# A change to a kernel

A Trainium2 kernel in Tile for eight cores. Each change is traced through the code before it is run; then its result is given, and at the end why.

## The inputs

From the reference program:

~~~python
kernel_name = 'mk_vit_tower_cls_d1_tok_img4096_r4_869221'
~~~

The reference program's inputs, by name, type and shape, before any split over the cores:

~~~text
x: bfloat16 [32, 128, 64, 2]
cls_tok: bfloat16 [1, 1, 1024]
L0_tok_log_dt: bfloat16 [128]
L0_tok_B: bfloat16 [128, 64, 2]
L0_tok_inv_A_real: bfloat16 [128, 64]
L0_tok_A_imag: bfloat16 [128, 64]
L0_attn_Wq: bfloat16 [1024, 1024]
L0_attn_Wk: bfloat16 [256, 1024]
L0_attn_Wv: bfloat16 [256, 1024]
L0_attn_Wo: bfloat16 [1024, 1024]
L0_ffn_w: bfloat16 [1024, 1024]
L0_ffn_b: bfloat16 [1024]
~~~

## The kernel

This version passes the check below. Parts that the changes do not touch are left out, as marked.

~~~python
import math
import ml_dtypes
import numpy as np
import concourse.bass as bass
from concourse import mybir
BF = mybir.dt.bfloat16
F32 = mybir.dt.float32
ALU = mybir.AluOpType
ACTF = mybir.ActivationFunctionType
AX = mybir.AxisListType
ALL = ("core_a", "core_b", "hbm")
G8 = [list(range(8))]
MAGIC = 12582912.0
TWO_PI = 6.2831845
NEG = -1.0e30
LV = [float(i) for i in range(16)] + [16.0 * i for i in range(8)] + [128.0 * i for i in range(8)] + [1.0]
NL = len(LV)
def input_shard_spec():
    return {
        "x": (None, ALL, None, None),
        "L0_tok_log_dt": (ALL,),
        "L0_tok_B": (ALL, None, None),
# ... lines 23 to 30 left out
def _rope_tables():
    DH = 32
# ... lines 33 to 43 left out
    return np.tile(np.cos(emb), (4, 1)), np.tile(np.sin(emb), (4, 1))
def _constants():
# ... lines 46 to 48 left out
    R = np.zeros((128, 128), np.float32)
# ... lines 50 to 73 left out
def kernel(tc, ins, outs):
# ... lines 75 to 79 left out
    V, S, T, P, Y = nc.vector, nc.scalar, nc.tensor, nc.gpsimd, nc.sync
    mm = T.matmul
    with tc.sbuf_pool(name="sb", bufs=1) as sb, tc.sbuf_pool(name="wk", bufs=2) as wk, \
            tc.sbuf_pool(name="rawp", bufs=3) as rawp, \
            tc.psum_pool(name="ps", bufs=2) as ps:
        def acc(name, dt=F32, n=512, p=128, tag="m"):
            return ps.tile([p, n], dt, name=name, tag=tag, bufs={"t": 5, "m": 3}[tag])
        prm = sb.tile([16, 256], BF, name="prm")
        ldt = sb.tile([128, 16], BF, name="ldt")
        c1 = sb.tile([128, 256], BF, name="c1")
        xs = sb.tile([128, 4, 128], BF, name="xs")
        wa = sb.tile([128, 1024], BF, name="wa", tag="wa")
        wb = sb.tile([64, 1024], BF, name="wb")
        with tc.manual_schedule(engines={mybir.EngineType.Activation}):
# ... lines 94 to 101 left out
        idn = c1[:, 0:128]
# ... lines 103 to 105 left out
        wo = sb.tile([128, 1024], BF, name="wo", tag="wo")
        Y.dma_start(out=wo[:], in_=ins["L0_attn_Wo"][:, :])
        wf = sb.tile([128, 1024], BF, name="wf", tag="wf")
        Y.dma_start(out=wf[:], in_=ins["L0_ffn_w"][:, :])
        cb = sb.tile([128, 10 * 128], BF, name="cb")
        Y.dma_start(out=cb[:], in_=cb_d[:, :])
        cls = sb.tile([1, 1024], BF, name="cls")
        Y.dma_start(out=cls[:], in_=ins["cls_tok"][0, :, :])
        bB = sb.tile([128, 1024], BF, name="bB")
        Y.dma_start(out=bB[:], in_=ins["L0_ffn_b"][:].rearrange("(o f) -> o f", o=1).broadcast_to([128, 1024]))
        def cbk(i):
            return cb[:, i * 128:(i + 1) * 128]
        COS, SIN, ROT, VM, BD, SEL, MEAN = cbk(0), cbk(1), cbk(2), [cbk(3), cbk(4)], [cbk(5), cbk(6)], [cbk(7), cbk(8)], cbk(9)
        SGN, HPI, NMAG, ONE, EPS = (cf[:, 40 + i:41 + i] for i in range(5))
        sw = sb.tile([128, 48, 32], BF, name="sw")
        rw = sb.tile([128, 48, 8, 32], BF, name="rw")
        ro = sb.tile([128, 8, 8, 128], BF, name="ro")
        rf = sb.tile([128, 8, 8, 128], BF, name="rf")
        sh = sb.tile([128, 8, 512], BF, name="sh", tag="B8")
        rh = sb.tile([128, 8, 512], BF, name="rh")
        og = [nc.dram_tensor(f"ogd{b}", [8, 128, 512], BF) for b in range(2)]
        ol = [sb.tile([128, 8, 512], BF, name=f"ol{i}") for i in range(3)]
        with tc.collective(replica_groups=G8, shared_outs=[rw[:], ro[:], rf[:], rh[:]] + [o_[:, :, :] for o_ in og] + [o_[:] for o_ in ol], sems=14) as cc:
# ... lines 129 to 133 left out
            par = sb.tile([128, 64], F32, name="par")
# ... lines 135 to 142 left out
            wac = sb.tile([128, 1024], BF, name="wac", tag="w2a")
            wbc = sb.tile([64, 1024], BF, name="wbc", tag="w2b")
            rs = sb.tile([128, 2], F32, name="rs")
            def rowsum(i, src, dst, n):
                S.activation(dst[:], src[:], ACTF.Identity, accum_out=rs[0:n, i:i + 1])
            def centre(i, src, dst, n):
                P.tensor_scalar(rs[0:n, i:i + 1], rs[0:n, i:i + 1], -1.0 / 1024.0, None, op0=ALU.mult)
                V.tensor_scalar(dst[:], src[:], rs[0:n, i:i + 1], None, op0=ALU.add)
            with tc.manual_schedule(engines={mybir.EngineType.Activation, mybir.EngineType.DVE}):
                dt_t = sb.tile([128, 16], F32, name="dt_t")
                S.activation(dt_t[:], ldt[:], ACTF.Exp)
                eA = sb.tile([128, 16], F32, name="eA")
                S.activation(eA[:], par[:, 0:16], ACTF.Exp)
                rowsum(1, wb, wbc, 64)
                a_re = sb.tile([128, 16], F32, name="a_re")
                V.scalar_tensor_tensor(a_re[:], eA[:], -1.0, dt_t[:], op0=ALU.mult, op1=ALU.mult)
                fq = sb.tile([128, 16], F32, name="fq")
                V.scalar_tensor_tensor(fq[:], Aim, 1.0 / (2.0 * math.pi), dt_t[:], op0=ALU.mult, op1=ALU.mult)
                Lb = cf[:, 0:NL].unsqueeze(1).broadcast_to([128, 16, NL])
                yt = wk.tile([128, 16, NL], F32, name="yt", tag="scs")
                V.tensor_tensor(yt[:], fq[:].unsqueeze(2).broadcast_to([128, 16, NL]), Lb, op=ALU.mult)
                rt = wk.tile([128, 16, NL], F32, name="rt", tag="ri")
                V.tensor_scalar(rt[:], yt[:], MAGIC, MAGIC, op0=ALU.add, op1=ALU.subtract)
                V.tensor_tensor(yt[:], yt[:], rt[:], op=ALU.subtract)
                ab = wk.tile([128, 16, NL], F32, name="ab", tag="scs")
                V.scalar_tensor_tensor(ab[:], yt[:], -1.0, yt[:], op0=ALU.mult, op1=ALU.max)
                CT = sb.tile([128, 16, 32], BF, name="CT", tag="CT")
                CQ = sb.tile([128, 16, 32], BF, name="CQ", tag="CQ")
                V.tensor_scalar(CT[:], cps[:].rearrange("p (c h) -> p h c", h=16), SGN, None, op0=ALU.mult)
                V.tensor_scalar(CQ[:], cqs[:].rearrange("p (c h) -> p h c", h=16), -1.0, None, op0=ALU.mult)
                ar = wk.tile([128, 16, NL], F32, name="ar", tag="ri")
                P.tensor_tensor(ar[:], a_re[:].unsqueeze(2).broadcast_to([128, 16, NL]), Lb, op=ALU.mult)
                E = wk.tile([128, 16, NL], F32, name="E", tag="xq")
                S.activation(E[:], ar[:], ACTF.Exp)
                Pt = sb.tile([128, 16, 16], F32, name="Pt")
                Qt = sb.tile([128, 16, 16], F32, name="Qt")
                Rt = sb.tile([128, 16, 17], F32, name="Rt")
                It = sb.tile([128, 16, 17], F32, name="It")
                lo, hi = slice(0, 64), slice(64, 128)
                S.activation(Rt[:], ab[:, :, 16:33], ACTF.Sin, bias=HPI, scale=-TWO_PI)
                S.activation(It[:], yt[:, :, 16:33], ACTF.Sin, scale=TWO_PI)
                S.activation(Pt[lo], ab[lo, :, 0:16], ACTF.Sin, bias=cf[lo, 41:42], scale=-TWO_PI)
                S.activation(Pt[hi], yt[hi, :, 0:16], ACTF.Sin, scale=TWO_PI)
                S.activation(Qt[lo], yt[lo, :, 0:16], ACTF.Sin, scale=-TWO_PI)
                last_sin = S.activation(Qt[hi], ab[hi, :, 0:16], ACTF.Sin, bias=cf[hi, 41:42], scale=-TWO_PI)
                Rm = sb.tile([128, 16, 17], F32, name="Rm")
                Im = sb.tile([128, 16, 17], F32, name="Im")
                V.tensor_tensor(Rm[:], Rt[:], E[:, :, 16:33], op=ALU.mult)
                V.tensor_tensor(Im[:], It[:], E[:, :, 16:33], op=ALU.mult)
                Pm = sb.tile([128, 16, 16], BF, name="Pm")
                Qm = sb.tile([128, 16, 16], BF, name="Qm")
                P.tensor_tensor(Pm[:], Pt[:], E[:, :, 0:16], op=ALU.mult)
                P.tensor_tensor(Qm[:], Qt[:], E[:, :, 0:16], op=ALU.mult)
                def sm(name):
                    return sb.tile([128, 16], F32, name=name)
# ... lines 198 to 219 left out
                def bc8(t):
                    return t[:].unsqueeze(2).broadcast_to([128, 16, 8])
                v1, v2, v3, v4, Vr, Vi = (sb.tile([128, 16, 8], F32, name=f"v{i}") for i in range(6))
# ... lines 223 to 238 left out
            for i in range(4):
                us = slice(12 * i, 12 * i + 12)
                cc.remote_dma_broadcast_einops(rw[:, us], sw[:, us], remote_sem=sem[0], repeat="R p u d -> S p u R d")
            cc.wait_inc(sem[0], 64, acquire=[rw[:]])
            Re = wk.tile([128, 16, 8, 16], BF, name="Re", tag="hs")
            Ie = wk.tile([128, 16, 8, 16], BF, name="Ie", tag="hs")
            V2 = wk.tile([128, 16, 128], BF, name="V2", tag="xc", bufs=1)
            for g in range(4):
# ... lines 247 to 249 left out
                Vre = wk.tile([128, 4, 8, 32], BF, name="Vre", tag="ctx")
                Vie = wk.tile([128, 4, 8, 32], BF, name="Vie", tag="ri")
# ... lines 252 to 255 left out
                t1 = wk.tile([128, 4, 8, 16], BF, name="t1", tag="raw")
                t2 = wk.tile([128, 4, 8, 16], BF, name="t2", tag="tc")
# ... lines 258 to 260 left out
                X = sb.tile([128, 4, 8, 32], BF, name="X", tag=f"A8_{g}")
                t3 = wk.tile([128, 4, 8, 32], BF, name="t3", tag="ob")
                t4 = wk.tile([128, 4, 8, 32], BF, name="t4", tag="xT")
# ... lines 264 to 266 left out
                for hp in range(2):
                    kp = ps.tile([128, 512], F32, name="kp", tag="t", bufs=5)
# ... lines 269 to 278 left out
                if g > 0:
                    fs = slice(0 if g == 1 else 128 * g, 128 * (g + 1))
                    k = [None, 1, 12, 13][g]
                    cc.remote_dma_broadcast_einops(rh[:, :, fs], sh[:, :, fs], remote_sem=sem[k], rearrange="R p S f -> S p R f")
                    cc.wait_inc(sem[k], 16, acquire=[rh[:, :, fs]])
            def after(ins_, prev):
                tc.add_manual_dep(ins_.ins, prev.ins.name, mybir.DependencyInfo(mybir.DependencyClass.NoSync, mybir.DependencyReason.DATA), reason="order")
                return ins_
            ld = S.preload_act_table_set("natural_log_exp_and_others")
            after(ld, last_ssm)
            tc.add_manual_dep(ld.ins, last_sin.ins.name, mybir.DependencyInfo(mybir.DependencyClass.NoSync, mybir.DependencyReason.DATA), reason="table")
            state = {"ld": ld}
            def act(*a, **k):
                r = S.activation(*a, **k)
                if state["ld"] is not None:
                    tc.add_manual_dep(r.ins, state["ld"].ins.name, mybir.DependencyInfo(mybir.DependencyClass.NoSync, mybir.DependencyReason.DATA), reason="table")
                return r
            so = wk.tile([128, 8, 128], BF, name="so", tag="ob")
            sf = wk.tile([128, 8, 128], BF, name="sf", tag="ob")
            def out_weights(src, snd, rcv, sm_i, perm):
                if not perm:
                    am = sb.tile([128, 3], F32, name="wam")
                    after(V.tensor_reduce(am[:, 0:1], wf[:], axis=AX.X, op=ALU.max, apply_absolute_value=True), last_dve)
                    V.tensor_scalar(am[:, 1:2], am[:, 0:1], 1.0 / 127.0, 1e-8, op0=ALU.mult, op1=ALU.max)
                    V.reciprocal(am[:, 2:3], am[:, 1:2])
                    wq1 = wk.tile([128, 1024], F32, name="wq1", tag="xc", bufs=1)
                    V.tensor_scalar(wq1[:], wf[:], am[:, 2:3], 127.0, op0=ALU.mult, op1=ALU.min)
                    V.tensor_scalar(wq1[:], wq1[:], -128.0, MAGIC, op0=ALU.max, op1=ALU.add)
                    wfq = sb.tile([128, 1024], BF, name="wfq", tag="w2b")
                    V.tensor_scalar(wfq[:], wq1[:], -MAGIC, am[:, 1:2], op0=ALU.add, op1=ALU.mult)
                    src = wfq
                else:
                    wop = sb.tile([128, 2, 4, 4, 32], BF, name="wop", tag="w2a")
                    wv = wo[:].rearrange("p (j a g d) -> p j a g d", j=2, a=4, g=4)
                    for j in range(2):
                        P.tensor_copy(wop[:, j], wv[:, j].rearrange("p a g d -> p g a d"))
                    src = wop[:].rearrange("p j g a d -> p (j g a d)")
                tp = acc(f"two{sm_i}", BF, 1024)
                for k in range(8):
                    s_ap = src[:, k * 128:k * 128 + 128]
                    T.transpose(tp[:, k * 128:k * 128 + 128], s_ap, idn)
                after(S.copy(snd[:].rearrange("p k f -> p (k f)"), tp[:]), last_ssm)
                cc.remote_dma_broadcast_einops(rcv[:], snd[:], remote_sem=sem[sm_i], repeat="R p k f -> S p R k f")
                cc.wait_inc(sem[sm_i], 16, acquire=[rcv[:]])
            out_weights(wo, so, ro, 2, True)
            def row_stats(src_halves, p, nm):
                st = wk.tile([128, 2, 6], F32, name=f"st{nm}", tag="st")
                for i, s_ in enumerate(src_halves):
                    V.bn_stats(st[0:p, i], s_)
                mv = wk.tile([128, 2], F32, name=f"mv{nm}", tag="mv")
                V.bn_aggr(mv[0:p], st[0:p].rearrange("p a b -> p (a b)"))
                rstd = wk.tile([128, 2], F32, name=f"rstd{nm}", tag="rstd")
                act(rstd[0:p, 0:1], mv[0:p, 1:2], ACTF.Ln, bias=cf[0:p, 44:45])
                act(rstd[0:p, 1:2], rstd[0:p, 0:1], ACTF.Exp, scale=-0.5)
                return mv[0:p, 0:1], rstd[0:p, 1:2]
            class Ffn:
                def __init__(self, p, nm):
                    self.p, self.nm, self.bias = p, nm, []
                def wo(self, lhs_o, res, i):
                    p, nm = self.p, self.nm
                    if i == 0:
                        self.hp = []
                    hp_ = acc(f"h1{nm}{i}")
                    self.hp.append(hp_)
                    for n_, l in enumerate(lhs_o):
                        mm(hp_[0:p], l, ro[:, 4 * i:4 * i + 4, n_, :], start=(n_ == 0), stop=(n_ == 7))
                        if n_ == 0:
                            res(hp_, i)
                def quant(self, bias_rows):
                    p, nm, hp_ = self.p, self.nm, self.hp
                    h1 = self.h1 = wk.tile([128, 1024], F32, name=f"hs{nm}", tag="hs")
                    for i in range(2):
                        act(h1[:, 512 * i:512 * i + 512], hp_[i][:], ACTF.Identity)
                    mu, rsd = row_stats([hp_[0][:], hp_[1][:]], p, nm)
                    xc = wk.tile([128, 1024], F32, name=f"xc{nm}", tag="xc", bufs=1)
                    V.tensor_scalar(xc[:], h1[:], mu, None, op0=ALU.subtract)
                    sc = self.sc = wk.tile([128, 4], F32, name=f"sc{nm}", tag="sc")
                    V.tensor_reduce(sc[0:p, 0:1], xc[0:p], axis=AX.X, op=ALU.max, apply_absolute_value=True)
                    V.tensor_scalar(sc[0:p, 0:1], sc[0:p, 0:1], rsd, 1.0 / 127.0, op0=ALU.mult, op1=ALU.mult)
                    V.tensor_scalar(sc[0:p, 1:2], sc[0:p, 0:1], 1e-8, None, op0=ALU.max)
                    V.reciprocal(sc[0:p, 2:3], sc[0:p, 1:2])
                    V.tensor_tensor(sc[0:p, 3:4], sc[0:p, 2:3], rsd, op=ALU.mult)
                    xq = self.xq = wk.tile([128, 1024], BF, name=f"xq{nm}", tag="xq")
                    for i in range(2):
                        hsl = slice(512 * i, 512 * i + 512)
                        V.tensor_scalar(xc[0:p, hsl], xc[0:p, hsl], sc[0:p, 3:4], 127.0, op0=ALU.mult, op1=ALU.min)
                        self.qlast = V.tensor_scalar(xc[0:p, hsl], xc[0:p, hsl], -128.0, MAGIC, op0=ALU.max, op1=ALU.add)
                        act(xq[0:p, hsl], xc[0:p, hsl], ACTF.Identity, bias=cf[0:p, 42:43])
                def tq(self):
                    p, nm, xq = self.p, self.nm, self.xq
                    xT = self.xT = wk.tile([128, 8, 128], BF, name=f"xT{nm}", tag="xT")
                    for i in range(2):
                        hsl = slice(512 * i, 512 * i + 512)
                        self.bias.append(V.tensor_tensor(self.h1[:, hsl], self.h1[:, hsl], bB[:, hsl], op=ALU.add))
                    tc.add_manual_dep(self.bias[0].ins, self.qlast.ins.name, mybir.DependencyInfo(mybir.DependencyClass.NoSync, mybir.DependencyReason.DATA), reason="order")
                    for i in range(2):
                        tq = acc(f"tq{nm}{i}", BF, 1024)
                        for k in range(4):
                            kk = 4 * i + k
                            T.transpose(tq[:, k * 128:k * 128 + 128], xq[:, kk * 128:kk * 128 + 128], idn)
                        if i == 0:
                            act(xT[:, 0:4].rearrange("p k f -> p (k f)"), tq[:, 0:512], ACTF.Identity)
                        else:
                            V.tensor_copy(xT[:, 4:8].rearrange("p k f -> p (k f)"), tq[:, 0:512])
                def f(self, out_t, i):
                    p, nm = self.p, self.nm
                    hsl = slice(512 * i, 512 * i + 512)
                    fp_ = acc(f"fp{nm}{i}")
                    for k in range(8):
                        mm(fp_[0:p], self.xT[:, k, 0:p], rf[:, 4 * i:4 * i + 4, k, :], start=(k == 0), stop=(k == 7))
                    V.scalar_tensor_tensor(out_t[0:p, hsl], fp_[0:p], self.sc[0:p, 1:2], self.h1[0:p, hsl], op0=ALU.mult, op1=ALU.add)
            hv = rh[:].rearrange("p r (h l b) -> p (r h) l b", l=8, b=4)
            cosr = sb.tile([128, 4, 128], BF, name="cosr", tag="CT")
            sinr = sb.tile([128, 4, 128], BF, name="sinr", tag="CQ")
            rc = sb.tile([128, 4], F32, name="rc")
            sqs = []
            for i in range(4):
                q_ = sb.tile([128, 128, 2, 4], BF, name="sq", tag=f"A8_{i}")
                sqs.append(q_)
                h_ = hv[:, :, 2 * i:2 * i + 2, :].rearrange("p t l b -> p t (l b)")
                o_ = q_[:].rearrange("p t l b -> p t (l b)")
                if i % 2 == 0:
                    V.tensor_tensor(o_, h_, h_, op=ALU.mult)
                else:
                    act(o_, h_, ACTF.Square)
            rstd = sb.tile([128, 512], F32, name="rstd1", tag="wa")
            def stats():
                mean_ps, msq_ps = acc("meanp", tag="t"), acc("msqp", tag="t")
                for l in range(8):
                    mm(mean_ps[:], MEAN, hv[:, :, l, :].rearrange("p t b -> p b t"), start=(l == 0), stop=(l == 7))
                for l in range(8):
                    mm(msq_ps[:], MEAN, sqs[l // 2][:, :, l % 2, :].rearrange("p t b -> p b t"), start=(l == 0), stop=(l == 7))
                m2 = wk.tile([128, 512], F32, name="m2", tag="scs")
                act(m2[:], mean_ps[:], ACTF.Square)
                var = wk.tile([128, 512], F32, name="var", tag="scs")
                V.scalar_tensor_tensor(var[:], m2[:], -1.0, msq_ps[:], op0=ALU.mult, op1=ALU.add)
                V.tensor_scalar(var[:], var[:], 0.0, 1e-5, op0=ALU.max, op1=ALU.add)
                act(m2[:], var[:], ACTF.Ln)
                act(rstd[:], m2[:], ACTF.Exp, scale=-0.5)
                r3 = rstd[:].rearrange("p (b t) -> p b t", b=4)
                V.tensor_tensor(cosr[:], r3, COS.unsqueeze(1).broadcast_to([128, 4, 128]), op=ALU.mult)
                V.tensor_tensor(sinr[:], r3, SIN.unsqueeze(1).broadcast_to([128, 4, 128]), op=ALU.mult)
            def rcols():
                rc_ps = acc("rcps", tag="t")
                for b in range(4):
                    mm(rc_ps[:, b:b + 1], rstd[0:1, b * 128:b * 128 + 128], cf[0:1, 43:44], start=True, stop=True)
                V.tensor_copy(rc[:], rc_ps[:, 0:4])
            Qs = sb.tile([128, 8, 512], BF, name="Qs", tag="B8")
            Ks = sb.tile([128, 2, 512], BF, name="Ks", tag="wo")
            Vs = sb.tile([128, 4, 256], BF, name="Vs", tag="wf")
            RAW = {}
            def bsl(b):
                return slice(b * 128, b * 128 + 128)
            def wq_(k, u, j):
                return rw[:, 6 * k + u, 4 * j:4 * j + 4, :].rearrange("p a d -> p (a d)")
            def proj(b, grp):
                units = [(g, grp) for g in range(4)] if grp < 2 else [(4, 0), (4, 1)]
                n = 128 * len(units)
                pq = acc(f"pq{grp}")
                for i, (u, j) in enumerate(units):
                    for k in range(8):
                        mm(pq[:, i * 128:i * 128 + 128], wq_(k, u, j), hv[:, :, k, b], start=(k == 0), stop=(k == 7))
                raw = rawp.tile([128, 512], BF, name=f"raw{grp}", tag="raw")
                act(raw[:, 0:n], pq[:, 0:n], ACTF.Identity)
                RAW[b, grp] = raw
            def rope(b, grp):
                m = 4 if grp < 2 else 2
                n = 128 * m
                raw = RAW[b, grp]
                dst = Qs[:, 4 * grp:4 * grp + 4, bsl(b)] if grp < 2 else Ks[:, :, bsl(b)]
                pr = acc(f"pr{grp}")
                mm(pr[:, 0:n], ROT, raw[:, 0:n], start=True, stop=True)
                def v3(t):
                    return t[:, 0:n].rearrange("p (g t) -> p g t", g=m)
                def bc(t):
                    return t[:, b].unsqueeze(1).broadcast_to([128, m, 128])
                tc1 = wk.tile([128, 512], BF, name=f"tc{grp}", tag="tc")
                P.tensor_tensor(v3(tc1), v3(raw), bc(cosr), op=ALU.mult)
                ts1 = wk.tile([128, 512], BF, name=f"ts{grp}", tag="ts")
                V.tensor_tensor(v3(ts1), v3(pr), bc(sinr), op=ALU.mult)
                V.tensor_tensor(dst, v3(tc1), v3(ts1), op=ALU.add)
            def proj_v(b):
                pv = acc(f"pv{b}")
                for k in range(8):
                    mm(pv[:, 0:256], hv[:, :, k, b], rw[:, 6 * k + 5].rearrange("p a d -> p (a d)"), start=(k == 0), stop=(k == 7))
                act(Vs[:, b], pv[:, 0:256], ACTF.Identity, scale=rc[:, b:b + 1])
            def qkv(b, what="kqv"):
                for c in what:
                    if c == "v":
                        proj_v(b)
                    else:
                        grp = {"k": 2, "0": 0, "1": 1}[c]
                        proj(b, grp)
                        if (b, grp) != (0, 2):
                            rope(b, grp)
            nmq = []
            for i in range(2):
                t_ = sb.tile([128, 4, 128], BF, name=f"nmq{i}")
                P.memset(t_[:], 0.0)
                nmq.append(t_)
            ones32 = sb.tile([128, 32], BF, name="ones32")
            P.memset(ones32[:], 1.0)
            SC = 1.0 / math.sqrt(32.0)
            def bsl(b):
                return slice(b * 128, b * 128 + 128)
            spn = [0]
            def sp(b, j, a0):
                sps = []
                for a in (a0, a0 + 1):
                    s_ = ps.tile([128, 512], F32, name="sp", tag="t", bufs=5)
                    sps.append(s_)
                for g in range(4):
                    for a, s_ in zip((a0, a0 + 1), sps):
                        r32 = slice(32 * a, 32 * a + 32)
                        mm(s_[:, g * 128:g * 128 + 128], Qs[r32, 4 * j + g, bsl(b)], Ks[r32, j, bsl(b)], start=True, stop=True)
                spn[0] += 1
                ms = sb.tile([128, 2, 4, 128], BF, name="ms", tag=f"A8_{2 + spn[0] % 2}")
                mc = sb.tile([128, 2, 4, 128], BF, name="mc", tag=f"A8_{spn[0] % 2}")
                for i, s_ in enumerate(sps):
                    act(mc[:, i].rearrange("p g k -> p (g k)"), s_[:], ACTF.Identity)
                    P.affine_select(ms[:, i], mc[:, i], pattern=[[0, 4], [-1, 128]], compare_op=ALU.is_ge, fill=NEG, base=0, channel_multiplier=1)
                mh = wk.tile([128, 2, 4, 64], BF, name="mh", tag="tc")
                V.tensor_tensor(mh[:], ms[:, :, :, 0:64], ms[:, :, :, 64:128], op=ALU.max)
                for i, a in enumerate((a0, a0 + 1)):
                    V.tensor_reduce(nmq[b % 2][:, :, 32 * a + j], mh[:, i], axis=AX.X, op=ALU.max, negate=True)
            NM, EC = {}, {}
            def nmx(b, js=(0, 1)):
                nq = nmq[b % 2]
                scp = acc("scp", tag="t")
                for j in js:
                    mm(scp[:], KL[j][:], Qs[:, 4 * j:4 * j + 4, bsl(b)], start=(j == js[0]), stop=(j == js[-1]))
                scs = wk.tile([128, 512], F32, name="scs")
                act(scs[:], scp[:], ACTF.Identity)
                nmp = acc("nmp", BF, 1024, tag="t")
                for g in range(4):
                    T.transpose(nmp[:, g * 128:g * 128 + 128], nq[:, g, :], idn)
                nm = wk.tile([128, 512], BF, name="nm")
                V.scalar_tensor_tensor(nm[:], scs[:], -1.0, nmp[:, 0:512], op0=ALU.mult, op1=ALU.min)
                P.tensor_tensor(scs[:], scs[:], nm[:], op=ALU.add)
                ec = wk.tile([128, 512], BF, name="ec")
                act(ec[:], scs[:], ACTF.Exp, scale=SC)
                for j in js:
                    NM[b, j], EC[b, j] = nm, ec
            PM = {}
            CTX = [None] * 4
            def st(b, j):
                pts = []
                for a0 in (0, 2):
                    sts = []
                    for a in (a0, a0 + 1):
                        r32 = slice(32 * a, 32 * a + 32)
                        s_ = ps.tile([128, 512], F32, name="stp", tag="t", bufs=5)
                        mm(s_[:], Ks[r32, j, bsl(b)], Qs[r32, 4 * j:4 * j + 4, bsl(b)], start=True, stop=False)
                        sts.append(s_)
                    for a in (a0, a0 + 1):
                        r32 = slice(32 * a, 32 * a + 32)
                        mm(sts[a - a0][:], SEL[j][r32, :], NM[b, j][r32, :], start=False, stop=True)
                    for a in (a0, a0 + 1):
                        pt = rawp.tile([128, 4, 128], BF, name="pt", tag="pt")
                        act(pt[:].rearrange("p g q -> p (g q)"), sts[a - a0][:], ACTF.Exp, scale=SC)
                        pm_ = wk.tile([128, 4, 128], BF, name=f"pm{a}")
                        P.affine_select(pm_[:], pt[:], pattern=[[0, 4], [1, 128]], compare_op=ALU.is_ge, fill=0.0, base=0, channel_multiplier=-1)
                        pts.append(pm_)
                PM[b, j] = pts
            def pv_(b, j):
                pts, ec = PM[b, j], EC[b, j]
                if j == 0:
                    CTX[b] = wk.tile([128, 2, 512], BF, name="ctx")
                su = acc("su", tag="t")
                cx = acc("cx", tag="t")
                for a in range(4):
                    mm(su[32 * a:32 * a + 32, :], ones32[:], pts[a][:].rearrange("p g q -> p (g q)"), start=True, stop=False)
                mm(su[:], VM[j], ec[:], start=False, stop=True)
                for a in range(4):
                    kv = 4 * j + a
                    mm(cx[32 * a:32 * a + 32, :], Vs[:, b, kv * 32:kv * 32 + 32], pts[a][:].rearrange("p g q -> p (g q)"), start=True, stop=False)
                mm(cx[:], VL[j][:], ec[:], start=False, stop=True)
                ri = wk.tile([128, 512], F32, name="ri")
                act(ri[:], su[:], ACTF.Ln)
                act(ri[:], ri[:], ACTF.Exp, scale=-1.0)
                V.tensor_tensor(CTX[b][:, j], cx[:], ri[:], op=ALU.mult)
            FF = {}
            def wo_(b, i):
                def res_b(pt, i, b=b):
                    for l in range(4):
                        mm(pt[:, l * 128:l * 128 + 128], hv[:, :, 4 * i + l, b], idn, start=False, stop=False)
                if i == 0:
                    FF[b] = Ffn(128, f"b{b}")
                ctx = CTX[b]
                FF[b].wo([ctx[:, n_ // 4, (n_ % 4) * 128:(n_ % 4) * 128 + 128] for n_ in range(8)], res_b, i)
            OB = {}
            def ff_(b, i):
                if i == 0:
                    OB[b] = wk.tile([128, 1024], BF, name="ob")
                ob = OB[b]
                FF[b].f(ob, i)
                cs = slice(512 * i, 512 * i + 512)
                rwv = rw[:].rearrange("p u r d -> p (u r d)")
                rwp = [rwv[:, 4096 * q:4096 * q + 4096].rearrange("p (r f) -> p r f", r=8) for q in range(3)]
                k = 4 + 2 * b + i
                if b == 0:
                    o_ = og[i]
                    cc.remote_dma_broadcast_einops(o_[:, :, :], ob[:, cs], remote_sem=sem[k], repeat="R p f -> S R p f")
                    cc.wait_inc(sem[k], 16, acquire=[o_[:, :, :]] + ([rw[:]] if i == 0 else []))
                    src = o_[:, :, :].rearrange("r p f -> p r f")
                else:
                    dst = [None, None, rwp[0], rwp[1], rwp[2], ol[0][:], ol[1][:], ol[2][:]][2 * b + i]
                    cc.remote_dma_broadcast_einops(dst, ob[:, cs], remote_sem=sem[k], repeat="R p f -> S p R f")
                    cc.wait_inc(sem[k], 16, acquire=[dst])
                    src = dst
                for hf in range(2):
                    eng = S if hf == 1 and b == 3 else Y
                    eng.dma_start(out=out[16 * hf + b:16 * hf + 16:4, 1:129, cs].rearrange("r p f -> p r f"), in_=src[:, 4 * hf:4 * hf + 4, :])
            CL = {}
            def cls_post1():
                cp = acc("cls1")
                for r in range(8):
                    for n_ in range(8):
                        mm(cp[:, r:r + 1], ro[:, r, n_, :], vcT[:, n_ // 4:n_ // 4 + 1], start=(n_ == 0), stop=(n_ == 7))
                ch = col("ch")
                V.tensor_tensor(ch[:], cp[:, 0:8], ccb[:, 0:8], op=ALU.add)
                xcl2, rs2 = col_norm(ch[:], "b")
                cm = col("cm", n=4)
                V.tensor_reduce(cm[:, 0:1], xcl2[:], axis=AX.X, op=ALU.max, apply_absolute_value=True)
                mp = acc("cmx", tag="t")
                mm(mp[:, 0:128], cm[:, 0:1].broadcast_to([128, 128]), idn32[:], start=True, stop=True)
                V.tensor_reduce(cm[:, 1:2], mp[:, 0:128], axis=AX.X, op=ALU.max)
                V.tensor_scalar(cm[:, 1:2], cm[:, 1:2], rs2[:], 1.0 / 127.0, op0=ALU.mult, op1=ALU.mult)
                V.tensor_scalar(cm[:, 1:2], cm[:, 1:2], 1e-8, None, op0=ALU.max)
                V.reciprocal(cm[:, 2:3], cm[:, 1:2])
                V.tensor_tensor(cm[:, 3:4], cm[:, 2:3], rs2[:], op=ALU.mult)
                V.tensor_scalar(xcl2[:], xcl2[:], cm[:, 3:4], 127.0, op0=ALU.mult, op1=ALU.min)
                V.tensor_scalar(xcl2[:], xcl2[:], -128.0, MAGIC, op0=ALU.max, op1=ALU.add)
                xq8 = col("xq8", BF)
                V.tensor_scalar(xq8[:], xcl2[:], -MAGIC, None, op0=ALU.add)
                CL.update(xq8=xq8, ch=ch, cm=cm)
            def cls_post2():
                xq8, ch, cm = CL["xq8"], CL["ch"], CL["cm"]
                fp_ = acc("cls2")
                for r in range(8):
                    for k in range(8):
                        mm(fp_[:, r:r + 1], rf[:, r, k, :], xq8[:, k:k + 1], start=(k == 0), stop=(k == 7))
                V.tensor_tensor(ch[:], ch[:], ccb[:, 8:16], op=ALU.add)
                cy = col("cy", BF)
                V.scalar_tensor_tensor(cy[:], fp_[:, 0:8], cm[:, 1:2], ch[:], op0=ALU.mult, op1=ALU.add)
                op_ = acc("cls3", BF, 1024)
                T.transpose(op_[0:8, 0:128], cy[:], idn)
                co = sb.tile([8, 128], BF, name="co")
                V.tensor_copy(co[:], op_[0:8, 0:128])
                Y.dma_start(out=out[:, 0, :].rearrange("c (k p) -> k c p", k=8), in_=co[:].unsqueeze(1).broadcast_to([8, 32, 128]))
            def interleave(a_, d_):
                n, m = len(a_), len(d_)
                di = 0
                for i, f in enumerate(a_):
                    f()
                    while di < m and di * n < (i + 1) * m:
                        d_[di]()
                        di += 1
                for f in d_[di:]:
                    f()
            def A(b):
                return [lambda: sp(b, 0, 0), lambda: sp(b, 0, 2), lambda: sp(b, 1, 0), lambda: sp(b, 1, 2),
                        lambda: nmx(b), lambda: st(b, 0), lambda: st(b, 1), lambda: pv_(b, 0), lambda: pv_(b, 1)]
            def mix(b):
                r = A(b)[5:]
                if b == 3:
                    return r
                n = A(b + 1)[:5]
                return [n[0], r[0], n[1], r[1], n[2], r[2], n[3], r[3], n[4]]
            def Q(b):
                def pr2():
                    rope(b, 2)
                    proj(b, 1)
                    rope(b, 0)
                def pv2():
                    proj_v(b)
                    rope(b, 1)
                return [lambda: proj(b, 2), lambda: proj(b, 0), pr2, pv2]
            def W(b):
                def w2():
                    wo_(b, 1)
                    FF[b].quant(bB[:])
                return [lambda: wo_(b, 0), w2]
            def Fp(b):
                return [lambda: FF[b].tq(), lambda: ff_(b, 0), lambda: ff_(b, 1)]
            proj(0, 2)
            stats()
            proj(0, 0)
            proj(0, 1)
            out_weights(wf, sf, rf, 3, False)
            rcols()
            for g_ in (2, 0, 1):
                rope(0, g_)
            proj_v(0)
            idn32 = sb.tile([128, 128], F32, name="idn32")
            V.tensor_copy(idn32[:], idn)
            mean32 = sb.tile([128, 128], F32, name="mean32")
            P.memset(mean32[:], 1.0 / 1024.0)
            def col(name, dt=F32, n=8):
                return sb.tile([128, n], dt, name=name)
            def col_mean(src, nm):
                mp = acc(f"cm{nm}", tag="t")
                mm(mp[:, 0:8], mean32[:], src, start=True, stop=True)
                m_ = col(f"mn{nm}", n=1)
                V.tensor_reduce(m_[:], mp[:, 0:8], axis=AX.X, op=ALU.add)
                return m_
            def col_norm(src, nm):
                m_ = col_mean(src, nm)
                xc_ = col(f"ccx{nm}")
                V.tensor_scalar(xc_[:], src, m_[:], None, op0=ALU.subtract)
                x2 = col(f"cx2{nm}")
                V.tensor_tensor(x2[:], xc_[:], xc_[:], op=ALU.mult)
                v_ = col_mean(x2[:], nm + "v")
                r_ = col(f"crs{nm}", n=1)
                act(r_[:], v_[:], ACTF.Ln, bias=EPS)
                act(r_[:], r_[:], ACTF.Exp, scale=-0.5)
                return xc_, r_
            ctp = acc("ctp", tag="t")
            for k in range(8):
                mm(ctp[:, k:k + 1], cls[:, k * 128:k * 128 + 128], idn[0:1, 0:1], start=True, stop=True)
            for k in range(8):
                mm(ctp[:, 8 + k:9 + k], bB[0:1, k * 128:k * 128 + 128], idn[0:1, 0:1], start=True, stop=True)
            ccb = col("ccb", n=16)
            V.tensor_copy(ccb[:], ctp[:, 0:16])
            xcl, rcl = col_norm(ccb[:, 0:8], "a")
            xc8 = col("xc8", BF)
            V.tensor_scalar(xc8[:], xcl[:], rcl[:], None, op0=ALU.mult)
            kvp = acc("kvp", tag="t")
            for j in range(2):
                for k in range(8):
                    mm(kvp[:, j:j + 1], rw[:, 6 * k + 4, 4 * j:4 * j + 4, :].rearrange("p a d -> p (a d)"), xc8[:, k:k + 1], start=(k == 0), stop=(k == 7))
            for j in range(2):
                for k in range(8):
                    mm(kvp[:, 2 + j:3 + j], rw[:, 6 * k + 5, 4 * j:4 * j + 4, :].rearrange("p a d -> p (a d)"), xc8[:, k:k + 1], start=(k == 0), stop=(k == 7))
            kvc = sb.tile([128, 4], F32, name="kvc")
            V.tensor_copy(kvc[:], kvp[:, 0:4])
            vcT = sb.tile([128, 2], BF, name="vcT")
            V.tensor_copy(vcT[:], kvp[:, 2:4])
            vrow = acc("vrow", tag="t")
            for j in range(2):
                mm(vrow[:, j * 128:j * 128 + 128], vcT[:, j:j + 1].broadcast_to([128, 128]), idn, start=True, stop=True)
            KL, VL = [], []
            for j in range(2):
                kl = sb.tile([128, 128], BF, name=f"KL{j}")
                V.tensor_scalar(kl[:], BD[j], kvc[:, j:j + 1], None, op0=ALU.mult)
                vl = sb.tile([128, 128], BF, name=f"VL{j}")
                V.tensor_tensor(vl[:], vrow[:, j * 128:j * 128 + 128], VM[j], op=ALU.mult)
                KL.append(kl)
                VL.append(vl)
            interleave(A(0)[:5], Q(1))
            interleave(mix(0), Q(2))
            interleave(mix(1), W(0) + Q(3) + Fp(0))
            interleave(mix(2), W(1) + [cls_post1, cls_post2] + Fp(1))
            interleave(mix(3), W(2) + Fp(2))
            W(3)[0]()
            W(3)[1]()
            FF[3].tq()
            ff_(3, 0)
            ff_(3, 1)
~~~

## The check

Each version is built for the chip and then run in the instruction-level simulator with its race detector on. The run must end, and the outputs must be finite and agree with the reference within bounds. A version can fail by a data race, a semaphore race, a deadlock, NaN or inf, wrong values, a read of memory that it has not written, or a refusal by the build. The simulator fills memory that was never written with NaN and refuses most reads of bytes that still belong to an earlier tile. Tile gives a tile its slot at its first write; tiles of one tag take their slots in the order in which the code first writes them, while other ready work may be reordered; a deadlock over slots is found when the kernel is built. The race detector takes semaphore waits and drains, with what follows from them, as order. Queue order serves between TensorE's matmuls and transposes, except in the row-tile case below; on another engine it does not order a compute instruction's write after an earlier compute instruction's read, whatever the distance. It also counts as data races, when nothing orders them, two engines on one PSUM bank and 32-partition quadrant, reads included; two matmuls from different row tiles of one tiling mode into one bank and quadrant; and two Pool instructions in which different Q7 cores both read or both write the same 16 partitions, the cores being counted from each operand's start partition. A wait on an engine's compute instruction covers its earlier compute instructions. Most reads of SBUF or PSUM bytes last written under another tensor's name are refused, padding included.

## Change 1, to the kernel above

~~~diff
--- before.py
+++ after.py
@@ -174,8 +174,8 @@
                 P.tensor_tensor(ar[:], a_re[:].unsqueeze(2).broadcast_to([128, 16, NL]), Lb, op=ALU.mult)
                 E = wk.tile([128, 16, NL], F32, name="E", tag="xq")
                 S.activation(E[:], ar[:], ACTF.Exp)
-                Pt = sb.tile([128, 16, 16], F32, name="Pt")
-                Qt = sb.tile([128, 16, 16], F32, name="Qt")
+                Pt = sb.tile([128, 16, 16], F32, name="Pt", tag="nq0")
+                Qt = sb.tile([128, 16, 16], F32, name="Qt", tag="nq1")
                 Rt = sb.tile([128, 16, 17], F32, name="Rt")
                 It = sb.tile([128, 16, 17], F32, name="It")
                 lo, hi = slice(0, 64), slice(64, 128)
@@ -333,7 +333,7 @@
                 return mv[0:p, 0:1], rstd[0:p, 1:2]
             class Ffn:
                 def __init__(self, p, nm):
-                    self.p, self.nm, self.bias = p, nm, []
+                    self.p, self.nm = p, nm
                 def wo(self, lhs_o, res, i):
                     p, nm = self.p, self.nm
                     if i == 0:
@@ -369,8 +369,7 @@
                     xT = self.xT = wk.tile([128, 8, 128], BF, name=f"xT{nm}", tag="xT")
                     for i in range(2):
                         hsl = slice(512 * i, 512 * i + 512)
-                        self.bias.append(V.tensor_tensor(self.h1[:, hsl], self.h1[:, hsl], bB[:, hsl], op=ALU.add))
-                    tc.add_manual_dep(self.bias[0].ins, self.qlast.ins.name, mybir.DependencyInfo(mybir.DependencyClass.NoSync, mybir.DependencyReason.DATA), reason="order")
+                        after(V.tensor_tensor(self.h1[:, hsl], self.h1[:, hsl], bB[:, hsl], op=ALU.add), self.qlast)
                     for i in range(2):
                         tq = acc(f"tq{nm}{i}", BF, 1024)
                         for k in range(4):
@@ -402,7 +401,7 @@
                 else:
                     act(o_, h_, ACTF.Square)
             rstd = sb.tile([128, 512], F32, name="rstd1", tag="wa")
-            def stats():
+            def stats_mm():
                 mean_ps, msq_ps = acc("meanp", tag="t"), acc("msqp", tag="t")
                 for l in range(8):
                     mm(mean_ps[:], MEAN, hv[:, :, l, :].rearrange("p t b -> p b t"), start=(l == 0), stop=(l == 7))
@@ -438,7 +437,7 @@
                 for i, (u, j) in enumerate(units):
                     for k in range(8):
                         mm(pq[:, i * 128:i * 128 + 128], wq_(k, u, j), hv[:, :, k, b], start=(k == 0), stop=(k == 7))
-                raw = rawp.tile([128, 512], BF, name=f"raw{grp}", tag="raw")
+                raw = rawp.tile([128, 512], BF, name=f"raw{grp}", tag="raw", bufs=5)
                 act(raw[:, 0:n], pq[:, 0:n], ACTF.Identity)
                 RAW[b, grp] = raw
             def rope(b, grp):
@@ -473,7 +472,7 @@
                             rope(b, grp)
             nmq = []
             for i in range(2):
-                t_ = sb.tile([128, 4, 128], BF, name=f"nmq{i}")
+                t_ = sb.tile([128, 4, 128], BF, name=f"nmq{i}", tag=f"nq{i}")
                 P.memset(t_[:], 0.0)
                 nmq.append(t_)
             ones32 = sb.tile([128, 32], BF, name="ones32")
@@ -589,18 +588,19 @@
                 for hf in range(2):
                     eng = S if hf == 1 and b == 3 else Y
                     eng.dma_start(out=out[16 * hf + b:16 * hf + 16:4, 1:129, cs].rearrange("r p f -> p r f"), in_=src[:, 4 * hf:4 * hf + 4, :])
-            CL = {}
-            def cls_post1():
+            def cls_post():
                 cp = acc("cls1")
                 for r in range(8):
                     for n_ in range(8):
                         mm(cp[:, r:r + 1], ro[:, r, n_, :], vcT[:, n_ // 4:n_ // 4 + 1], start=(n_ == 0), stop=(n_ == 7))
                 ch = col("ch")
                 V.tensor_tensor(ch[:], cp[:, 0:8], ccb[:, 0:8], op=ALU.add)
-                xcl2, rs2 = col_norm(ch[:], "b")
+                yield
+                xcl2, rs2 = yield from col_norm(ch[:], "b")
                 cm = col("cm", n=4)
                 V.tensor_reduce(cm[:, 0:1], xcl2[:], axis=AX.X, op=ALU.max, apply_absolute_value=True)
-                mp = acc("cmx", tag="t")
+                yield
+                mp = acc("cmx")
                 mm(mp[:, 0:128], cm[:, 0:1].broadcast_to([128, 128]), idn32[:], start=True, stop=True)
                 V.tensor_reduce(cm[:, 1:2], mp[:, 0:128], axis=AX.X, op=ALU.max)
                 V.tensor_scalar(cm[:, 1:2], cm[:, 1:2], rs2[:], 1.0 / 127.0, op0=ALU.mult, op1=ALU.mult)
@@ -611,9 +611,7 @@
                 V.tensor_scalar(xcl2[:], xcl2[:], -128.0, MAGIC, op0=ALU.max, op1=ALU.add)
                 xq8 = col("xq8", BF)
                 V.tensor_scalar(xq8[:], xcl2[:], -MAGIC, None, op0=ALU.add)
-                CL.update(xq8=xq8, ch=ch, cm=cm)
-            def cls_post2():
-                xq8, ch, cm = CL["xq8"], CL["ch"], CL["cm"]
+                yield
                 fp_ = acc("cls2")
                 for r in range(8):
                     for k in range(8):
@@ -621,11 +619,13 @@
                 V.tensor_tensor(ch[:], ch[:], ccb[:, 8:16], op=ALU.add)
                 cy = col("cy", BF)
                 V.scalar_tensor_tensor(cy[:], fp_[:, 0:8], cm[:, 1:2], ch[:], op0=ALU.mult, op1=ALU.add)
+                yield
                 op_ = acc("cls3", BF, 1024)
                 T.transpose(op_[0:8, 0:128], cy[:], idn)
                 co = sb.tile([8, 128], BF, name="co")
                 V.tensor_copy(co[:], op_[0:8, 0:128])
                 Y.dma_start(out=out[:, 0, :].rearrange("c (k p) -> k c p", k=8), in_=co[:].unsqueeze(1).broadcast_to([8, 32, 128]))
+                yield
             def interleave(a_, d_):
                 n, m = len(a_), len(d_)
                 di = 0
@@ -661,15 +661,6 @@
                 return [lambda: wo_(b, 0), w2]
             def Fp(b):
                 return [lambda: FF[b].tq(), lambda: ff_(b, 0), lambda: ff_(b, 1)]
-            proj(0, 2)
-            stats()
-            proj(0, 0)
-            proj(0, 1)
-            out_weights(wf, sf, rf, 3, False)
-            rcols()
-            for g_ in (2, 0, 1):
-                rope(0, g_)
-            proj_v(0)
             idn32 = sb.tile([128, 128], F32, name="idn32")
             V.tensor_copy(idn32[:], idn)
             mean32 = sb.tile([128, 128], F32, name="mean32")
@@ -677,7 +668,7 @@
             def col(name, dt=F32, n=8):
                 return sb.tile([128, n], dt, name=name)
             def col_mean(src, nm):
-                mp = acc(f"cm{nm}", tag="t")
+                mp = acc(f"cm{nm}")
                 mm(mp[:, 0:8], mean32[:], src, start=True, stop=True)
                 m_ = col(f"mn{nm}", n=1)
                 V.tensor_reduce(m_[:], mp[:, 0:8], axis=AX.X, op=ALU.add)
@@ -688,50 +679,157 @@
                 V.tensor_scalar(xc_[:], src, m_[:], None, op0=ALU.subtract)
                 x2 = col(f"cx2{nm}")
                 V.tensor_tensor(x2[:], xc_[:], xc_[:], op=ALU.mult)
+                yield
                 v_ = col_mean(x2[:], nm + "v")
                 r_ = col(f"crs{nm}", n=1)
                 act(r_[:], v_[:], ACTF.Ln, bias=EPS)
                 act(r_[:], r_[:], ACTF.Exp, scale=-0.5)
                 return xc_, r_
-            ctp = acc("ctp", tag="t")
-            for k in range(8):
-                mm(ctp[:, k:k + 1], cls[:, k * 128:k * 128 + 128], idn[0:1, 0:1], start=True, stop=True)
-            for k in range(8):
-                mm(ctp[:, 8 + k:9 + k], bB[0:1, k * 128:k * 128 + 128], idn[0:1, 0:1], start=True, stop=True)
             ccb = col("ccb", n=16)
-            V.tensor_copy(ccb[:], ctp[:, 0:16])
-            xcl, rcl = col_norm(ccb[:, 0:8], "a")
-            xc8 = col("xc8", BF)
-            V.tensor_scalar(xc8[:], xcl[:], rcl[:], None, op0=ALU.mult)
-            kvp = acc("kvp", tag="t")
-            for j in range(2):
+            vcT = sb.tile([128, 2], BF, name="vcT")
+            KL = [sb.tile([128, 128], BF, name=f"KL{j}") for j in range(2)]
+            VL = [sb.tile([128, 128], BF, name=f"VL{j}") for j in range(2)]
+            def cls_pre():
+                ctp = acc("ctp")
                 for k in range(8):
-                    mm(kvp[:, j:j + 1], rw[:, 6 * k + 4, 4 * j:4 * j + 4, :].rearrange("p a d -> p (a d)"), xc8[:, k:k + 1], start=(k == 0), stop=(k == 7))
-            for j in range(2):
+                    mm(ctp[:, k:k + 1], cls[:, k * 128:k * 128 + 128], idn[0:1, 0:1], start=True, stop=True)
                 for k in range(8):
-                    mm(kvp[:, 2 + j:3 + j], rw[:, 6 * k + 5, 4 * j:4 * j + 4, :].rearrange("p a d -> p (a d)"), xc8[:, k:k + 1], start=(k == 0), stop=(k == 7))
-            kvc = sb.tile([128, 4], F32, name="kvc")
-            V.tensor_copy(kvc[:], kvp[:, 0:4])
-            vcT = sb.tile([128, 2], BF, name="vcT")
-            V.tensor_copy(vcT[:], kvp[:, 2:4])
-            vrow = acc("vrow", tag="t")
-            for j in range(2):
-                mm(vrow[:, j * 128:j * 128 + 128], vcT[:, j:j + 1].broadcast_to([128, 128]), idn, start=True, stop=True)
-            KL, VL = [], []
-            for j in range(2):
-                kl = sb.tile([128, 128], BF, name=f"KL{j}")
-                V.tensor_scalar(kl[:], BD[j], kvc[:, j:j + 1], None, op0=ALU.mult)
-                vl = sb.tile([128, 128], BF, name=f"VL{j}")
-                V.tensor_tensor(vl[:], vrow[:, j * 128:j * 128 + 128], VM[j], op=ALU.mult)
-                KL.append(kl)
-                VL.append(vl)
-            interleave(A(0)[:5], Q(1))
-            interleave(mix(0), Q(2))
-            interleave(mix(1), W(0) + Q(3) + Fp(0))
-            interleave(mix(2), W(1) + [cls_post1, cls_post2] + Fp(1))
-            interleave(mix(3), W(2) + Fp(2))
-            W(3)[0]()
-            W(3)[1]()
-            FF[3].tq()
-            ff_(3, 0)
-            ff_(3, 1)
+                    mm(ctp[:, 8 + k:9 + k], bB[0:1, k * 128:k * 128 + 128], idn[0:1, 0:1], start=True, stop=True)
+                V.tensor_copy(ccb[:], ctp[:, 0:16])
+                yield
+                xcl, rcl = yield from col_norm(ccb[:, 0:8], "a")
+                xc8 = col("xc8", BF)
+                V.tensor_scalar(xc8[:], xcl[:], rcl[:], None, op0=ALU.mult)
+                yield
+                kvp = acc("kvp")
+                for j in range(2):
+                    for k in range(8):
+                        mm(kvp[:, j:j + 1], rw[:, 6 * k + 4, 4 * j:4 * j + 4, :].rearrange("p a d -> p (a d)"), xc8[:, k:k + 1], start=(k == 0), stop=(k == 7))
+                for j in range(2):
+                    for k in range(8):
+                        mm(kvp[:, 2 + j:3 + j], rw[:, 6 * k + 5, 4 * j:4 * j + 4, :].rearrange("p a d -> p (a d)"), xc8[:, k:k + 1], start=(k == 0), stop=(k == 7))
+                kvc = sb.tile([128, 4], F32, name="kvc")
+                V.tensor_copy(kvc[:], kvp[:, 0:4])
+                V.tensor_copy(vcT[:], kvp[:, 2:4])
+                for j in range(2):
+                    V.tensor_scalar(KL[j][:], BD[j], kvc[:, j:j + 1], None, op0=ALU.mult)
+                yield
+                vrow = acc("vrow")
+                for j in range(2):
+                    mm(vrow[:, j * 128:j * 128 + 128], vcT[:, j:j + 1].broadcast_to([128, 128]), idn, start=True, stop=True)
+                for j in range(2):
+                    V.tensor_tensor(VL[j][:], vrow[:, j * 128:j * 128 + 128], VM[j], op=ALU.mult)
+                yield
+            cp_, cq_ = cls_pre(), cls_post()
+            def W0(b):
+                wo_(b, 0)
+            def W1(b):
+                wo_(b, 1)
+                FF[b].quant(bB[:])
+            def run(*fs):
+                for f in fs:
+                    if hasattr(f, "__next__"):
+                        next(f)
+                    else:
+                        f[0](*f[1:])
+            def TQ(b):
+                FF[b].tq()
+            with tc.manual_schedule(engines={mybir.EngineType.PE}):
+                next(cp_)
+                proj(0, 2)
+                stats_mm()
+                next(cp_)
+                proj(0, 0)
+                next(cp_)
+                proj(0, 1)
+                next(cp_)
+                proj(1, 2)
+                next(cp_)
+                rcols()
+                rope(0, 2)
+                rope(0, 0)
+                proj_v(0)
+                rope(0, 1)
+                proj(1, 0)
+                sp(0, 0, 0)
+                rope(1, 2)
+                out_weights(wf, sf, rf, 3, False)
+                sp(0, 0, 2)
+                proj(1, 1)
+                sp(0, 1, 0)
+                rope(1, 0)
+                proj_v(1)
+                sp(0, 1, 2)
+                rope(1, 1)
+                proj(2, 2)
+                nmx(0)
+                proj(2, 0)
+                st(0, 0)
+                rope(2, 2)
+                proj(2, 1)
+                sp(1, 0, 0)
+                rope(2, 0)
+                pv_(0, 0)
+                st(0, 1)
+                proj_v(2)
+                sp(1, 0, 2)
+                rope(2, 1)
+                proj(3, 2)
+                pv_(0, 1)
+                sp(1, 1, 0)
+                proj(3, 0)
+                rope(3, 2)
+                sp(1, 1, 2)
+                W0(0)
+                rope(3, 0)
+                W1(0)
+                nmx(1)
+                proj(3, 1)
+                st(1, 0)
+                proj_v(3)
+                sp(2, 0, 0)
+                rope(3, 1)
+                pv_(1, 0)
+                st(1, 1)
+                TQ(0)
+                sp(2, 0, 2)
+                ff_(0, 0)
+                pv_(1, 1)
+                sp(2, 1, 0)
+                ff_(0, 1)
+                sp(2, 1, 2)
+                next(cq_)
+                W0(1)
+                next(cq_)
+                nmx(2)
+                W1(1)
+                st(2, 0)
+                next(cq_)
+                sp(3, 0, 0)
+                pv_(2, 0)
+                st(2, 1)
+                next(cq_)
+                sp(3, 0, 2)
+                TQ(1)
+                ff_(1, 0)
+                pv_(2, 1)
+                sp(3, 1, 0)
+                next(cq_)
+                ff_(1, 1)
+                sp(3, 1, 2)
+                next(cq_)
+                W0(2)
+                nmx(3)
+                W1(2)
+                st(3, 0)
+                pv_(3, 0)
+                st(3, 1)
+                TQ(2)
+                ff_(2, 0)
+                pv_(3, 1)
+                ff_(2, 1)
+                W0(3)
+                W1(3)
+                TQ(3)
+                ff_(3, 0)
+                ff_(3, 1)
~~~

### Trace

1. Hunks in order.
 - `Pt`, `Qt` take sb tags `nq0`, `nq1`.
 - `Ffn.bias` goes; `tq` orders both bias adds through `after(..., self.qlast)`.
 - `stats` becomes `stats_mm`.
 - `raw` gets `bufs=5`.
 - `nmq{i}` takes tag `nq{i}`.
 - `cls_post1/2` become one generator, with `cmx` on PSUM tag `m`.
 - The early call block goes; `col_mean` moves to tag `m`; `col_norm` yields once.
 - The cls prologue becomes `cls_pre`, with `ccb`, `vcT`, `KL`, `VL` named beforehand.
 - The interleave calls become one list under `manual_schedule` for PE.

2. Tags `nq0/nq1`. `Pt` is 16·16·4 = 1024 bytes per partition and `nmq0` is 4·128·2 = 1024. The printed readers of `Pt`, `P.tensor_tensor(Pm[:], Pt[:], ...)`, come earlier in the code; lines 198 to 219 are left out but also precede the memset. `P.memset(t_[:], 0.0)` is the first write under the new name and covers the whole tile. Two tiles of 1 KiB are saved, and two more raw slots of 512·2 bytes cost 2 KiB, so the sum is level.

3. Bias adds. `after` records (new, prev) just as the removed manual dependency did, with qlast on the same Vector engine. qlast is set in `quant`, which W1(b) calls before TQ(b) for b = 0, 1, 2, 3. No cycle arises, because qlast does not read the biased h1.

4. Generator counts. `cls_pre` yields after ctp, inside col_norm, after xc8, after KL, and after VL: five. The list calls `next(cp_)` before proj(0,2), after stats_mm, after proj(0,0), after proj(0,1) and after proj(1,2): five. `cls_post` yields after ch, inside col_norm, after the first tensor_reduce, after xq8, after cy, and after the DMA: six. The `next(cq_)` calls follow sp(2,1,2), W0(1), st(2,0), st(2,1), sp(3,1,0) and sp(3,1,2): six. There is neither a StopIteration nor an unfinished tail. KL and VL are thus written before nmx(0) and pv_(0,0).

5. Are all producers ahead of consumers in the fixed PE order?
 - sp(0,0,0) needs rope(0,2) and rope(0,0), both earlier; sp(0,1,0) needs rope(0,1), earlier.
 - sp(1,1,0) follows rope(1,1), sp(2,0,0) follows rope(2,1), and sp(3,0,0) follows rope(3,1).
 - nmx(b) follows four sp(b) calls each time.
 - proj_v(b) precedes pv_(b,0) for every b, and W0(b) follows pv_(b,1).
 - rcols comes before proj_v(0), so `rc` is written before `scale=rc[:, b:b + 1]`.

 All twelve proj/rope pairs are present, proj first.

6. Raw slots, five. (0,2), (0,0), (0,1), (1,2), (1,0) fill them. The sixth, proj(1,1), takes the slot of (0,2), whose reader rope(0,2) is earlier. The seventh, proj(2,2), needs (0,0): rope(0,0) is earlier. The ninth, proj(2,1), needs (1,2): rope(1,2) is earlier. The last, (3,1), needs (2,0), already roped. With the old three slots, four projections before the first rope would have stuck; `bufs=5` closes that.

7. Tag `wf`, one slot. `Vs` shares it, and its first write is now in proj_v(0), while `out_weights(wf, sf, rf, 3, False)` stands after sp(0,0,0) and rope(1,2). Does the late reader of wf lock against Vs? The readers are `V.tensor_reduce(am[:, 0:1], wf[:], ...)` and `V.tensor_scalar(wq1[:], wf[:], ...)`.
 - They need the wf load, last_dve and the single `xc` slot, whose earlier tile is V2 from the state-space part.
 - None of that needs proj_v(0) or a later PE instruction, and Vector is not under the manual schedule here. They can run ahead, wf is released, and the Scalar write of Vs gets the slot.
 - Meanwhile the pv bank is held, but that is one of three `m` banks.
 - The transposes of `wfq` (tag `w2b`, previous tile wbc) come later on PE and are not readers of wf.

 The wait is therefore a chain, not a ring.

8. PSUM `m`, three banks, PE in code order. hp0 is taken at W0(0), pr at rope(3,0), hp1 at W1(0): three, and pr frees through Vector's ts1. For b = 1: cls1, hp0, then col_mean `b` at the next `next(cq_)`, then hp1 after cls1 has been read by the ch add. For b = 2, hp0 and hp1 stand with only nmx (tag `t`) between. `two3` is freed by `S.copy`. In the prologue ctp, pq2, cma, pq0, cmav, pq1, kvp and so on each have a reader that needs only earlier PE work. Tag `t` never needs more than two at once within one function.

9. wk tags.
 - ctx has two slots: pv_(2,0) needs CTX[0], last read in W1(0), and pv_(3,0) needs CTX[1], read in W1(1); both earlier.
 - nm/ec: nmx(2) reuses nmx(0), last read by pv_(0,1); earlier.
 - pm tiles: each pv_ now comes before a third st, so two slots suffice.
 - `xc`: wq1 is written before xcb0.
 - `ob`: so, sf, ob0, in that order.
 - nmq[0] is rewritten by sp(2,0,0), after nmx(0).
 - A8: sp's first call takes A8_3 and A8_1, after stats_mm read the squares.

10. Remote writes into rw. ff_(1,0) on another core writes `rwp[0]` over this core's rw. Are this core's reads of rw over by then? They are proj, proj_v and kvp; the last are proj(3,1) and proj_v(3). Both precede TQ(0) and ff_(0,0) on PE. The ob of ff_(0,0) depends on a matmul behind them, and the Trainium skill's TensorE page states that matmuls start and complete in program order. Sending ob is therefore proof that rw has been read. The receiver's `cc.wait_inc(sem[k], 16, acquire=[...] + ([rw[:]] if i == 0 else []))` stands before its own ff_(1,0). This order is now fixed by the PE list. Semaphores keep their own index each, 2 to 11 among the printed ones here, once per use.

11. rf. Its receive `cc.wait_inc(sem[3], 16, acquire=[rcv[:]])` is traced before ff_(0,0) and before cls2, so every reader is behind it. The send needs sf from PE transposes, and PE work before it needs nothing from rf. No cross-core ring appears.

12. New operands. vrow and ctp on tag `m` are still [128,512] F32 in one bank, and each column group has its own start with no other group open. The Vector multiply for VL has one PSUM input. `cls_post` reads `idn32` and `mean32`, written before the block. The row-tiled sp and st matmuls keep one bank per row tile.

13. Weighing. Nothing followed to a failure. The riskiest new access is the write of Vs into wf's slot ahead of the out_weights text; it is closed by `V.tensor_scalar(wq1[:], wf[:], am[:, 2:3], ...)`, which needs no later PE work. Next is the rw overwrite, closed by proj_v(3) standing before ff_(0,0). What remains is how the builder combines a fixed PE order with slots. The forecast is a pass.

Verdict before the run: it passes the check (chance of passing: 80 in 100).

### Result

The version passed the check.

## Why change 1 passed

A near version was refused by the build:

~~~text
ValueError: Not enough space for pool "rawp" with 8 kb per partition, max_allocated=0 in MemoryType.SB. There was 6.9375 kb per partition left
Pool allocated at kernel.py:94
~~~

From that version to this one:

~~~diff
--- before.py
+++ after.py
@@ -175,6 +175,6 @@
                 E = wk.tile([128, 16, NL], F32, name="E", tag="xq")
                 S.activation(E[:], ar[:], ACTF.Exp)
-                Pt = sb.tile([128, 16, 16], F32, name="Pt")
-                Qt = sb.tile([128, 16, 16], F32, name="Qt")
+                Pt = sb.tile([128, 16, 16], F32, name="Pt", tag="nq0")
+                Qt = sb.tile([128, 16, 16], F32, name="Qt", tag="nq1")
                 Rt = sb.tile([128, 16, 17], F32, name="Rt")
                 It = sb.tile([128, 16, 17], F32, name="It")
@@ -473,5 +473,5 @@
             nmq = []
             for i in range(2):
-                t_ = sb.tile([128, 4, 128], BF, name=f"nmq{i}")
+                t_ = sb.tile([128, 4, 128], BF, name=f"nmq{i}", tag=f"nq{i}")
                 P.memset(t_[:], 0.0)
                 nmq.append(t_)
~~~

The tightest place is SBUF space, a limit seen in the message and code. `raw` with `bufs=5` takes 5 × 512 × 2 bytes = 5 KiB. `pt`, at the pool's `bufs=3`, takes 3 × 4 × 128 × 2 bytes = 3 KiB. That is the "8 kb per partition" of the refusal, against 6.9375 left. With three raw slots the pool takes 6 KiB, which fits.

The differing lines put `nmq{i}` into the slots of `Pt` and `Qt` through `tag=f"nq{i}"`. Each tile is 1024 bytes per partition (16·16·4 and 4·128·2), so two slots go. That leaves 6.9375 + 2 = 8.9375 KiB, 0.9375 above the need.

Sharing is sound on the printed lines. The printed reads of `Pt` and `Qt` are the multiplies into `Pm` and `Qm`. `P.memset(t_[:], 0.0)` is the first write of each `nmq` and covers the whole slot, so no read meets bytes under the old name.

The new PE order keeps the other risk closed: `proj_v(3)` and `proj(3, 1)` precede `ff_(0, 0)`, whose wait acquires `rw[:]`. A later send into `rwp[0]` therefore waits for every core's count on `sem[4]`.

On a chip. No chip run of this version is shown, and a pass in the simulator leaves that open.

The trace in hindsight. Step 2 decided it: 2 KiB more in `rawp`, 2 KiB fewer in `sb`. It gave no total; the near run supplies the margin.

Step 6, "The last, (3,1), needs (2,0)": the twelfth raw tile takes the seventh's slot, (2,2), whose rope is also earlier. Step 6, "would have stuck": with three slots the waiting write is `act(raw...)` on the Scalar engine, while PE can still reach `rope(0, 2)` with three `m` banks (not run).

Step 10, "2 to 11 among the printed ones": the printed uses span 0 to 13, and `sem[0]` takes four broadcasts.

Step 2 rests partly on left-out lines 198 to 219. The pass settles the slot doubt of step 13 for the build.

To carry over. When a change adds `bufs` to one pool, balance the bytes against slots freed elsewhere by shared tags. For each shared tag, check that the new tile's writes cover every byte before it is read, and that the old tile's last read needs neither the new tile's first write nor work behind it.
